# A change to a kernel

A Trainium2 kernel in raw Bass. Each change is traced through the code before it is run; then its result is given, and at the end why.

## The inputs

From the reference program:

~~~python
kernel_name = 'mk_perceiver_d2_seqx_r8_4f14db'
~~~

The reference program's inputs, by name, type and shape:

~~~text
x: float32 [1, 128, 512]
ctx_4096: float32 [1, 2048, 512]
L0_xattn_Wq: float32 [512, 4096]
L0_xattn_Wk: float32 [512, 512]
L0_xattn_Wv: float32 [512, 512]
L0_xattn_Wo: float32 [4096, 512]
L0_attn_wq_a: float32 [128, 512]
L0_attn_q_a_ln_w: float32 [128]
L0_attn_wq_b: float32 [4096, 128]
L0_attn_wkv_a: float32 [96, 512]
L0_attn_kv_a_ln_w: float32 [32]
L0_attn_wkv_b: float32 [6144, 32]
L0_attn_wo: float32 [512, 4096]
L0_ffn_gate_w: float32 [513, 3]
L0_ffn_gate_b: float32 [3]
L0_ffn_w1: float32 [3, 512, 512]
L0_ffn_b1: float32 [3, 512]
L0_ffn_w2: float32 [3, 512, 512]
L0_ffn_b2: float32 [3, 512]
L1_xattn_Wq: float32 [512, 4096]
L1_xattn_bq: float32 [4096]
L1_xattn_Wkv: float32 [512, 2048]
L1_xattn_bkv: float32 [2048]
L1_xattn_Wo: float32 [4096, 512]
L1_xattn_bo: float32 [512]
L1_attn_in_proj_w: float32 [18560, 512]
L1_attn_conv_w: float32 [10240, 1, 4]
L1_attn_conv_b: float32 [10240]
L1_attn_dt_bias: float32 [128]
L1_attn_A_log: float32 [128]
L1_attn_D: float32 [128]
L1_attn_norm_w: float32 [8192]
L1_attn_out_proj_w: float32 [512, 8192]
L1_ffn_weight: float32 [512, 512]
L1_ffn_bias: float32 [512]
L1_ffn_gate_w: float32 [8, 512]
L1_ffn_in_channel_scale: float32 [8, 512]
L1_ffn_out_channel_scale: float32 [8, 512]
~~~

## The kernel

This version passes the check below. Parts that the changes do not touch are left out, as marked.

~~~python
import math
from contextlib import ExitStack
import concourse.bass as bass
from concourse import mybir
ALU = mybir.AluOpType
ACT = mybir.ActivationFunctionType
AX = mybir.AxisListType
F32 = mybir.dt.float32
F32R = mybir.dt.float32r
P = 128
TOK = 128
D = 512
DC = D // P
CTX = 2048
# ... lines 15 to 21 left out
class Tally:
    def __init__(self, before=()):
        self.before, self.count = dict(before), {}
    def add(self, name, by=1):
        self.count[name] = self.count.get(name, 0) + by
    def local(self, name):
        return self.count.get(name, 0)
# ... lines 29 to 48 left out
SLOTS = 17
SCORE_BANKS = 2
OUT_BANKS, MAX_BANK, WORK_BANKS = (2, 3), 4, (5, 6, 7)
DELAY = 2
POOL_TILES = 11
def attention_plan(layer, tiles, per_kv, per_pair):
    chunks, value_steps = (tiles + 3) // 4, (tiles + 1) // 2
    def keys(c):
        return [("K", c)], [("KOUT", c)]
    def values(k, g):
        return [("V", k)], [("VOUT", k, g)]
    def both(pair):
        return pair[0] + pair[1]
    def first_queries():
        return [("QA", 0), ("QB", 0), ("QC", 0), ("QCOL", 0), ("QHI", 0), ("QLO", 0)]
# ... lines 64 to 74 left out
    def opening(between):
        plan = []
        for k in range(tiles):
# ... lines 78 to 94 stand in the diff
        between[5] = [("WK",)]
        plan += opening(between)
    plan += boundary(-1, 0, [])
    for g in range(GROUPS):
# ... lines 99 to 103 left out
        for i in range(tiles + DELAY):
# ... lines 105 to 107 left out
            if i == 1 and ahead:
                plan += [("QHI", h), ("QLO", h)]
            if i == 2 and new_values:
                plan += [("WV",)]
            if new_keys and i % 4 == 0 and i // 4 < chunks:
                fill, out = keys(i // 4)
                plan += fill
                evictions += out
            if next_values and i >= 3 and i % 2 == 1:
                fill, out = values(next_values.pop(0), g)
                plan += fill
                evictions += out
            if g and i == 2:
                plan += [("WO", g - 1, 2), ("WO", g - 1, 3), ("XADD",)]
            if i == 14 and h + 1 < GROUPS and (h + 1) % per_kv == 0:
                plan += [("WK",)]
            if scored:
                plan += [("S", h, k)]
            if i < tiles:
                plan += [("EXP", g, i)]
            if scored:
                plan += [("KEEP", h, k)]
            if i + 1 < tiles:
                plan += [("SUB", g, i + 1)]
            if scored:
                plan += [("MAX", h, k)]
            if 1 <= i <= tiles:
                plan += [("SUM", g, i - 1)] if ahead or i <= POOL_TILES else []
                plan += [("PV", g, i - 1)]
                plan += [] if ahead or i <= POOL_TILES else [("COL", g, i - 1)]
            if g and i == 1:
                plan += [("WOA", g - 1, 0), ("WO", g - 1, 1)]
            plan += evictions
        if ahead:
            plan += boundary(g, h, [e for k in next_values for e in both(values(k, g))])
        else:
            plan += [("HOLD", g), ("COLS", g), ("INV", g), ("SPREAD", g), ("OUT", g)]
            plan += [("WOA", g, 0)] + [("WO", g, j) for j in (1, 2, 3)] + [("XADD",)]
# ... lines 146 to 152 stand in the diff
    "WV": {"wv_hi": 2, "wv_lo": 2},
    "QA": {"work": 1, "q_part": 1},
    "QB": {"q_part": 1},
# ... lines 156 to 159 left out
    "K": {"work": 1, "k_full": 1},
    "KOUT": {"k_hi": 1, "k_lo": 1},
    "V": {"work": 1, "v_full": 1},
    "VOUT": {"v_out": 1},
# ... lines 164 to 182 left out
ITEMS = {"WK": 1, "WV": 2, "QA": 4, "WOA": 1, "WO": 1}
STEPS = {
# ... lines 185 to 194 stand in the diff
                  ("f_scaled", 1), ("f_biased", 1), ("f_y", 1), ("f_x_sum", 1)],
    "pool_steps": [("m_cleared", 2), ("m_spread", 6), ("m_cpad_clear", 1), ("m_cpad_ready", 4)],
# ... lines 197 to 205 left out
def build(nc, a, out):
# ... lines 207 to 217 left out
    with ExitStack() as ctx:
        sems = {}
        def sem(name):
            name = SHARED.get(name, (name, 0))[0]
            if name not in sems:
                sems[name] = ctx.enter_context(nc.semaphore(name))
            return sems[name]
        def reach(name, times=1):
            return sem(name), SHARED.get(name, (name, 0))[1] + times
        banks = ctx.enter_context(nc.psum_tensor("banks", [P, 8, 512], F32))
        PV_BANK = 7
        const = place("const", [P, C_WIDTH])
        ident = const[:, C_IDENT:C_IDENT + P]
        ones = const[:, C_ONES:C_ONES + P]
        x = place("x", [TOK, D])
        xlnT = place("xlnT", [P, DC, TOK])
# ... lines 234 to 236 left out
        xln = rows
        where[0] += P * 4
        shared = where[0]
        KMAX = CTX + TOK
        ctx_hi = place("ctx_hi", [P, DC, KMAX], F32R)
        ctx_lo = place("ctx_lo", [P, DC, KMAX], F32R)
        attn_base = where[0]
        values = place("values", [P, 17, 256])
        where[0] = attn_base + 2 * 17 * 256 * 4
        k_base = where[0]
        k_hi = place("k_hi", [P, KMAX], F32R)
        k_lo = place("k_lo", [P, KMAX], F32R)
        scores_base = where[0]
        scores = place("scores", [P, SLOTS, 512])
# ... lines 251 to 259 left out
        wk_hi = place("wk_hi", [P, DC, P], F32R)
        wk_lo = place("wk_lo", [P, DC, P], F32R)
# ... lines 262 to 351 left out
        def ln_dve(dve, n):
            nc.vector.bn_stats(ln[:, 0:6], x[:]).then_inc(sem("ln_stats"), 1)
            dve.wait_ge(*reach("ln_stats", n + 1))
            nc.vector.bn_aggr(ln[:, 6:8], ln[:, 0:6]).then_inc(sem("ln_aggr"), 1)
            dve.wait_ge(*reach("ln_aggr", n + 1))
            nc.vector.tensor_scalar(ln[:, 8:9], ln[:, 7:8], EPS, None, ALU.add).then_inc(sem("ln_var"), 1)
            rsqrt_dve(dve, ln[:, 8:9], ln[:, 9:10], ln[:, 11:12])
            nc.vector.tensor_scalar(xln[:], x[:], ln[:, 6:7], ln[:, 9:10], ALU.subtract,
                                    ALU.mult).then_inc(sem("xln_ready"), 1)
# ... lines 361 to 374 left out
            dve.wait_ge(*reach("root_step", 3 * n + 3))
        def ln_pool(pool, n):
            rsqrt_pool(pool, "ln_var", n + 1, ln[:, 8:9], ln[:, 9:10])
        def ln_act(act, n):
            act.wait_ge(*reach("xln_turned", n + 1))
            nc.scalar.activation(xlnT[:], banks[:, PV_BANK, :], ACT.Copy).then_inc(sem("xlnT_ready"), 1)
        def ln_pe_turn(pe, n):
            pe.wait_ge(*reach("xln_ready", n + 1))
            for c in range(DC):
                mm = pe.transpose(banks[:, PV_BANK, c * P:(c + 1) * P], xln[:, c * P:(c + 1) * P], ident)
            mm.then_inc(sem("xln_turned"), 1)
        def ln_pe(pe, n):
            ln_pe_turn(pe, n)
            pe.wait_ge(*reach("xlnT_ready", n + 1))
        def three_passes(pe, dst, pairs, start=True, stop=True):
            for n, (w_hi, w_lo, m_hi, m_lo) in enumerate(pairs):
                pe.matmul(dst, w_hi, m_hi, start=start and n == 0, stop=False)
                pe.matmul(dst, w_hi, m_lo, start=False, stop=False)
# ... lines 393 to 415 stand in the diff
            return ap.unsqueeze(2).broadcast_to([P, n, w])
        def flat(ap):
# ... lines 418 to 421 left out
                               start=start and h == 0, stop=stop and h == 3)
            return mm
# ... lines 424 to 429 stand in the diff
                self.before = before.totals() if before else {}
                items = sum(by * self.before.get(kind, 0) for kind, by in ITEMS.items())
                self.slot_before = [(items + RING - 1 - s) // RING for s in range(RING)]
            def sem(self, name):
                return sem("x_" + name)
            def item(self, t, number=0):
                n = sum(by * t.local(kind) for kind, by in ITEMS.items()) + number
# ... lines 437 to 442 left out
            def walk(self, visit, early=None):
                tally = Tally(self.before)
                for n, e in enumerate(self.plan):
# ... lines 446 to 452 left out
            def work_bank(self, t):
                return WORK_BANKS[t.local("work") % len(WORK_BANKS)]
            def key_part(self, c):
                return c * 512, min(512, self.tiles * P - c * 512)
            def sync(self, sp):
                L = self.layer
                Wk, Wv = a[f"Wk{L}"], a[f"Wv{L}"]
# ... lines 460 to 466 stand in the diff
                        sp.dma_start(rows[:], a["bo1"].broadcast_to([P, D])).then_inc(sem("bo_in"), 16)
                def load(src, user, value):
# ... lines 469 to 475 left out
                    between(n + 1)
                def visit(e, t):
                    n = t.local(e[0])
                    if e[0] == "WK":
                        load(Wk[:, n * P:(n + 1) * P], "wk_lo", t.at("wk_lo") + 1)
                    elif e[0] == "WV":
# ... lines 482 to 486 left out
                    elif e[0] in ("WOA", "WO"):
                        g, j = e[1:]
                        if (g, j) == (GROUPS - 1, 0):
                            if L == 0:
                                mla_first_loads(sp)
                            else:
                                sp.wait_ge(self.sem("k_full"), t.at("k_full"))
# ... lines 494 to 500 left out
            def pe(self, pe):
# ... lines 502 to 508 left out
                def ring_item(t, number):
                    weights, landed = self.item(t, number)
                    pe.wait_ge(*landed)
# ... lines 512 to 521 stand in the diff
                        dst = self.q_bank
                        w = [ring_item(t, c if kind == "QA" else c - 4) for c in range(DC)]
                        for h in {"QA": (0, 1), "QB": (2,), "QC": (3,)}[kind]:
                            for c in range(DC):
                                mm = pe.matmul(dst[:, h * P:(h + 1) * P], w[c][:, h * P:(h + 1) * P], xlnT[:, c, :],
                                               start=(c == 0), stop=(c == 3))
                        mm.then_inc(self.sem("q_part"), 1)
                    elif kind == "K":
                        c = e[1]
                        out = t.at("k_full") + 1
                        dst = bank_for(self.work_bank(t), "k_lo", out)
                        key_done[c] = out
                        if c == 0:
# ... lines 535 to 544 stand in the diff
                        value_done[e[1]] = out
# ... lines 546 to 552 stand in the diff
                                              [(ctx_hi[:, d, k], ctx_lo[:, d, k], wv_hi[:, d, :], wv_lo[:, d, :])
                                               for d in range(DC)])
                        mm.then_inc(self.sem("v_full"), 1)
                    elif kind == "S":
                        tile, u = e[2], self.unit(e)
                        dst = bank_for(u % SCORE_BANKS, "s_max", t.at("s_max") + 1)
# ... lines 559 to 561 left out
                        k = slice(tile * P, (tile + 1) * P)
                        three_passes(pe, dst, [(k_hi[:, k], k_lo[:, k], q_hi[:], q_lo[:])]
                                     ).then_inc(self.sem("s_full"), 1)
                    elif kind == "TURN":
                        dst = bank_for(self.work_bank(t), "m_neg", t.at("m_neg") + 1)
                        pe.wait_ge(self.sem("s_max"), t.at("s_max"))
                        for h in range(4):
                            mm = pe.transpose(dst[:, h * P:(h + 1) * P], top[:, h * P:(h + 1) * P], ident)
                        mm.then_inc(self.sem("m_turned"), 1)
                    elif kind == "ROW":
                        pe.wait_ge(self.sem("m_diag"), t.at("m_diag"))
                        if t.local("ROW"):
                            pe.wait_ge(self.sem("subs"), t.at("subs"))
                        pe.matmul(banks[:, MAX_BANK, :], ones, flat(diag[:]), start=True, stop=True
                                  ).then_inc(self.sem("m_row"), 1)
                    elif kind == "PV":
                        g, tile = e[1:]
                        u = self.unit(e)
                        pe.wait_ge(self.sem("exps"), self.before.get("exps", 0) + u + 1)
# ... lines 581 to 585 left out
                        pe.matmul(banks[:, OUT_BANKS[g % 2], :], values[:, tile, kv * P:(kv + 1) * P],
                                  scores[:, u % SLOTS, :], start=(tile == 0), stop=(tile == self.tiles - 1)
                                  ).then_inc(self.sem("pv"), 1)
                    elif kind == "COL":
# ... lines 590 to 592 left out
                        column_sums(pe, g, scores[:, self.unit(e) % SLOTS, :], tile == POOL_TILES, False)
# ... lines 594 to 599 left out
                    elif kind == "SPREAD":
                        dst = bank_for(self.work_bank(t), "scaled", t.at("scaled") + 1)
                        pe.wait_ge(self.sem("e_diag"), t.at("e_diag"))
                        pe.matmul(dst, ones, flat(diag_sum[:]), start=True, stop=True).then_inc(self.sem("e_row"), 1)
                    elif kind in ("WOA", "WO"):
                        j = e[2]
                        if kind == "WOA":
                            self.x_bank = bank_for(self.work_bank(t), "x_sum", t.at("x_sum") + 1)
                            if self.layer == 0:
                                pe.wait_ge(self.sem("scaled"), t.at("scaled"))
                            else:
                                pe.wait_ge(self.sem("heads_out"), t.local("OUT"))
                        w = ring_item(t, 0)
                        pe.matmul(self.x_bank, heads[:, j, :], w, start=(j == 0), stop=(j == 3)
                                  ).then_inc(self.sem("wo_part"), 1)
                self.walk(visit)
            def act(self, act, early=None):
# ... lines 617 to 624 stand in the diff
                        weights, landed = self.item(t)
                        act.wait_ge(*landed)
                        if t.local("K"):
                            act.wait_ge(self.sem("k_full"), t.at("k_full"))
                        nc.scalar.activation(wk_hi[:].rearrange("p c n -> p (c n)"), weights,
                                             ACT.Copy).then_inc(self.sem("wk_hi"), 1)
                    elif kind == "WV":
                        if t.local("V"):
                            act.wait_ge(self.sem("v_full"), t.at("v_full"))
                        for h in range(2):
                            weights, landed = self.item(t, h)
                            act.wait_ge(*landed)
                            nc.scalar.activation(wv_hi[:, 2 * h:2 * h + 2, :].rearrange("p c n -> p (c n)"), weights,
                                                 ACT.Copy).then_inc(self.sem("wv_hi"), 1)
                    elif kind == "QHI":
                        act.wait_ge(self.sem("q_col"), t.at("q_col"))
                        if t.local("S"):
                            act.wait_ge(self.sem("s_full"), t.at("s_full"))
                        nc.scalar.activation(q_hi[:], rows[:], ACT.Copy).then_inc(self.sem("q_hi"), 1)
                    elif kind == "K":
                        self.key_bank = bank
                    elif kind == "V":
                        self.value_bank = bank
                    elif kind == "KOUT":
                        o, w = self.key_part(e[1])
                        act.wait_ge(self.sem("k_full"), t.at("k_full"))
                        if t.local("S"):
                            act.wait_ge(self.sem("s_full"), t.at("s_full"))
                        if self.layer == 0:
                            nc.scalar.activation(k_hi[:, o:o + w], self.key_bank[:, 0:w], ACT.Copy
                                                 ).then_inc(self.sem("k_hi"), 1)
                        else:
                            kv = t.local("KOUT") // 4
                            nc.scalar.activation(k_hi[:, o:o + w], self.key_bank[:, 0:w], ACT.Identity,
                                                 bias=bias_k[:, kv:kv + 1]).then_inc(self.sem("k_hi"), 1)
                    elif kind == "VOUT":
# ... lines 661 to 663 left out
                        if g >= 0:
                            act.wait_ge(self.sem("pv"), self.before.get("pv", 0) + g * self.tiles + 2 * k + n)
                        nc.scalar.activation(values[:, 2 * k:2 * k + n, :].rearrange("p t n -> p (t n)"),
                                             self.value_bank[:, 0:256 * n], ACT.Copy).then_inc(self.sem("v_out"), 1)
                    elif kind == "KEEP":
                        u = self.unit(e)
                        act.wait_ge(self.sem("s_full"), t.at("s_full"))
                        if u >= SLOTS:
                            act.wait_ge(self.sem("pv"), self.before.get("pv", 0) + u - SLOTS + 1)
                            act.wait_ge(self.sem("sums"), self.before.get("sums", 0) + u - SLOTS + 1)
                        nc.scalar.activation(scores[:, u % SLOTS, :], banks[:, u % SCORE_BANKS, :],
                                             ACT.Copy).then_inc(self.sem("s_kept"), 1)
                    elif kind == "EXP":
                        s = scores[:, self.unit(e) % SLOTS, :]
                        act.wait_ge(self.sem("subs"), self.before.get("subs", 0) + self.unit(e) + 1)
                        nc.scalar.activation(s, s, ACT.Exp).then_inc(self.sem("exps"), 1)
                    elif kind == "HOLD":
# ... lines 681 to 683 left out
                        nc.scalar.activation(flat(heads[:]), banks[:, OUT_BANKS[e[1] % 2], :], ACT.Copy
                                             ).then_inc(self.sem("held"), 1)
                self.walk(visit, early)
            def dve(self, dve, early=None):
                def minus(out, in0, hi):
                    return nc.vector.tensor_tensor(out, in0, hi.bitcast(F32), ALU.subtract)
                def visit(e, t):
# ... lines 691 to 696 stand in the diff
                        ctx_dve_block(dve, e[1])
                    elif kind == "WK":
                        dve.wait_ge(self.sem("wk_hi"), t.at("wk_hi") + 1)
                        minus(wk_lo[:].rearrange("p c n -> p (c n)"), self.item(t)[0],
                              wk_hi[:].rearrange("p c n -> p (c n)")).then_inc(self.sem("wk_lo"), 1)
                    elif kind == "WV":
# ... lines 703 to 709 left out
                    elif kind == "QCOL":
                        g = e[1]
                        if self.layer == 1 and g == 0:
# ... lines 713 to 717 left out
                        if self.layer == 0:
# ... lines 719 to 729 left out
                    elif kind == "K":
# ... lines 731 to 733 left out
                    elif kind == "KOUT":
# ... lines 735 to 739 left out
                        else:
                            kv = t.local("KOUT") // 4
                            nc.vector.scalar_tensor_tensor(
                                k_lo[:, o:o + w], self.key_bank[:, 0:w], bias_k[:, kv:kv + 1],
                                k_hi[:, o:o + w].bitcast(F32), ALU.add, ALU.subtract).then_inc(self.sem("k_lo"), 1)
                    elif kind == "MAX":
                        u = self.unit(e)
                        dve.wait_ge(self.sem("s_kept"), self.before.get("s_kept", 0) + u + 1)
# ... lines 748 to 767 left out
                    elif kind == "SUB":
# ... lines 769 to 772 left out
                        dve.wait_ge(self.sem("s_kept"), self.before.get("s_kept", 0) + u + 1)
                        nc.vector.tensor_tensor(s, s, banks[:, MAX_BANK, :], ALU.add).then_inc(self.sem("subs"), 1)
# ... lines 775 to 786 left out
                    elif kind == "OUT":
                        g = e[1]
                        dst = flat(heads[:])
# ... lines 790 to 806 left out
                if not early:
                    dve.wait_ge(self.sem("x_sum"), self.before.get("x_sum", 0) + GROUPS)
            def pool(self, pool):
                def visit(e, t):
                    if e[0] == "SUM":
                        u = self.unit(e)
                        pool.wait_ge(self.sem("exps"), self.before.get("exps", 0) + u + 1)
# ... lines 814 to 860 left out
        def mla_pe(pe):
# ... lines 862 to 876 left out
            def q_up(n):
                if n == 0:
                    pe.wait_ge(*reach("m_aT_ready", 1))
# ... lines 880 to 894 left out
            def scores(n):
# ... lines 896 to 902 left out
            def turn_probs(n):
# ... lines 904 to 906 left out
                for h in range(4):
                    mm = pe.transpose(banks[:, 5, h * P:(h + 1) * P], m_p[:, n % 3, h, :], ident)
# ... lines 909 to 925 left out
            pe.wait_ge(*reach("m_spread", 6))
            absorbed(0)
            products(1)
            pe.wait_ge(*reach("xln_ready", 2))
            for c in range(DC):
                mm = pe.transpose(banks[:, PV_BANK, c * P:(c + 1) * P], xln[:, c * P:(c + 1) * P], ident)
            mm.then_inc(sem("xln_turned"), 1)
            products(1)
            pe.wait_ge(*reach("xlnT_ready", 2))
            pe.wait_ge(*reach("m_wa_in", 96))
            for c in range(DC):
                mm = pe.matmul(banks[:, 0, 0:224], xlnT[:, c, :], m_wa[:, c, :], start=(c == 0), stop=(c == 3))
# ... lines 938 to 940 left out
            pe.wait_ge(*reach("m_a_ready", 1))
            pe.transpose(banks[:, 1, 0:P], m_a[:, 0:P], ident)
            pe.transpose(banks[0:96, 1, P:2 * P], m_a[:, P:224], ident).then_inc(sem("m_aT_full"), 1)
# ... lines 944 to 946 left out
            for n in range(QUADS + 2):
# ... lines 948 to 955 left out
                if n < QUADS:
                    scores(n)
# ... lines 958 to 963 left out
        def mla_act(act):
            def absorbed(half):
                act.wait_ge(*reach("m_wabs_full", half + 1))
                nc.scalar.activation(m_wabs[:, 512 * half:512 * (half + 1)], banks[:, 2 + half, :],
                                     ACT.Copy).then_inc(sem("m_wabs"), 1)
# ... lines 969 to 972 left out
            def nope(n):
# ... lines 974 to 976 left out
                nc.scalar.activation(m_q[:, n % 2, :, 64:96], heads_of(banks[:, 2, 256:384]),
                                     ACT.Copy).then_inc(sem("m_nope"), 1)
# ... lines 979 to 981 left out
            nc.scalar.activation(m_rot[:, 0], banks[:, 0, 0:P], ACT.Square,
                                 accum_out=ln[:, 12:13]).then_inc(sem("m_sq"), 1)
            nc.scalar.activation(m_rot[:, 1, 0, :], banks[:, 0, P:P + 32], ACT.Square,
                                 accum_out=ln[:, 13:14]).then_inc(sem("m_sq"), 1)
# ... lines 986 to 990 left out
            nc.scalar.activation(m_aT[64:96, 1, :], banks[64:96, 1, P:2 * P], ACT.Copy,
                                 scale=m_lnw[64:96, 1:2]).then_inc(sem("m_aT_ready"), 1)
# ... lines 993 to 995 left out
            for n in range(QUADS + 2):
                if n >= 2:
                    act.wait_ge(*reach("m_u_full", n - 1))
                    nc.scalar.activation(m_u[:, n - 2, :], banks[:, 0, 0:P], ACT.Copy).then_inc(sem("m_u_ready"), 1)
                if n < QUADS:
# ... lines 1001 to 1003 left out
                    nc.scalar.activation(m_qT[0:96, n % 2, :], banks[0:96, 3, :],
                                         ACT.Copy).then_inc(sem("m_qT_ready"), 1)
                if n + 1 < QUADS:
                    nope(n + 1)
                if 0 <= n - 1 < QUADS:
# ... lines 1009 to 1011 left out
                    nc.scalar.activation(m_pT[:, (n - 1) % 2, :], banks[:, 5, :],
                                         ACT.Copy).then_inc(sem("m_pT_ready"), 1)
# ... lines 1014 to 1029 left out
        def mla_dve(dve):
            dve.wait_ge(*reach("m_sq", 2))
            nc.vector.tensor_scalar(ln[:, 14:15], ln[:, 12:13], 1.0 / 128, RMS_EPS, ALU.mult, ALU.add)
            nc.vector.tensor_scalar(ln[:, 15:16], ln[:, 13:14], 1.0 / 32, RMS_EPS, ALU.mult,
                                    ALU.add).then_inc(sem("m_var"), 1)
            dve.wait_ge(*reach("m_var", 1))
# ... lines 1036 to 1038 left out
            rotate(dve, banks[:, 0, 160:224:2].unsqueeze(1), banks[:, 0, 161:224:2].unsqueeze(1),
                   m_a[:, 128:160].unsqueeze(1), m_a[:, 160:192].unsqueeze(1), 1, 0).then_inc(sem("m_a_ready"), 1)
            dve.wait_ge(*reach("m_a_ready", 1))
# ... lines 1042 to 1049 left out
            for n in range(QUADS + 1):
# ... lines 1051 to 1060 left out
                if n < QUADS:
# ... lines 1062 to 1064 left out
                    nc.vector.scalar_tensor_tensor(
                        m_p[:, n % 3], heads_of(banks[:, 7, :]), MLA_SCALE,
                        per_head(const[:, C_CAUSAL:C_CAUSAL + P], 4, P), ALU.mult, ALU.add).then_inc(sem("m_masked"), 1)
# ... lines 1068 to 1071 left out
            nc.vector.tensor_tensor(x[:], x[:], banks[:, 1, :], ALU.add).then_inc(sem("m_x_sum"), 1)
            dve.wait_ge(*reach("m_x_sum", 1))
# ... lines 1074 to 1088 left out
        def mla_pool(pool):
            pool.wait_ge(*reach("m_a_ready", 1))
# ... lines 1091 to 1102 left out
        def moe_sync(sp):
            def second(e):
                sp.dma_start(e_w2[:, e], a["e_w2"][e].rearrange("(c p) n -> p c n", p=P)).then_inc(sem(f"e_w2_in{e}"), 16)
# ... lines 1106 to 1111 left out
            sp.wait_ge(*reach("m_x_sum", 1))
        def moe_pe(pe):
            for e in range(3):
                pe.wait_ge(sem(f"e_w1_in{e}"), 16)
                for f in range(DC):
                    for c in range(DC):
                        mm = pe.matmul(banks[:, 3 + e, f * P:(f + 1) * P], e_w1[:, e, c, f * P:(f + 1) * P],
                                       xlnT[:, c, :], start=(c == 0), stop=(c == 3))
# ... lines 1120 to 1124 left out
            for c in range(DC):
                pe.matmul(banks[:, 1, 0:3], xlnT[:, c, :], e_gw[:, c, 0:3], start=(c == 0), stop=False)
            pe.matmul(banks[:, 1, 0:3], ones[0:1, :], e_row[0:1, 4:7], start=False, stop=False)
            pe.wait_ge(*reach("e_ratio", 1))
# ... lines 1129 to 1135 stand in the diff
                if e == 0:
                    pe.wait_ge(*reach("e_b2_in", 16))
                pe.matmul(banks[:, bank, :], ones[0:1, :], e_b2[0:1, e * D:(e + 1) * D],
# ... lines 1139 to 1143 left out
        def moe_act(act):
            act.wait_ge(*reach("xln_ready", 3))
            nc.scalar.activation(e_act[:, 0].rearrange("p c n -> p (c n)"), xln[:], ACT.Abs,
                                 accum_out=e_s[:, 0:1]).then_inc(sem("e_abs"), 1)
            ln_act(act, 2)
            act.wait_ge(*reach("e_small_in", 64))
            act.wait_ge(*reach("e_abs", 1))
# ... lines 1151 to 1158 left out
            nc.scalar.activation(e_s[:, 8:11], banks[:, 1, 0:3], ACT.Exp, bias=e_s[:, 5:6],
                                 accum_out=e_s[:, 6:7]).then_inc(sem("e_exp"), 1)
            hidden(1)
            hidden(2)
        def moe_dve(dve):
# ... lines 1164 to 1169 left out
            dve.wait_ge(*reach("e_abs", 1))
# ... lines 1171 to 1181 left out
            dve.wait_ge(*reach("e_exp", 1))
# ... lines 1183 to 1269 left out
        def ssm_pe(pe):
# ... lines 1271 to 1346 left out
            pe.transpose(banks[:, 2, 0:P], s_acumT[:], ident).then_inc(sem("s_acum_full"), 1)
# ... lines 1348 to 1371 left out
        def ssm_act(act):
            act.wait_ge(*reach("s_dt_full", 1))
            nc.scalar.activation(s_dt[:, 4, :], banks[:, 0, 0:P], ACT.Abs).then_inc(sem("s_dt_abs"), 1)
            act.wait_ge(*reach("s_dt_abs", 1))
# ... lines 1376 to 1436 left out
            def split_gate(b):
# ... lines 1438 to 1441 left out
                for h in range(2):
                    nc.scalar.activation(gate_hi[:, 2 * h:2 * h + 2, :], s_w[:, n % NSLOT, 2 * h:2 * h + 2, :],
                                         ACT.Copy).then_inc(sem("gate_hi"), 1)
            nc.scalar.activation(xT_hi[:], xlnT[:], ACT.Copy).then_inc(sem("s_xT_hi"), 1)
# ... lines 1446 to 1448 left out
            nc.scalar.activation(s_acumT[:], banks[:, 1, 0:P], ACT.Copy).then_inc(sem("s_acumT_ready"), 1)
# ... lines 1450 to 1510 left out
        def ssm_dve(dve):
# ... lines 1512 to 1546 left out
            def silu(m, dst=None):
                dve.wait_ge(*reach("s_conv_tanh", m + 1))
                if dst is None:
                    dst = s_chan[:, m % 2]
# ... lines 1551 to 1637 left out
        def ffn_pe(pe):
# ... lines 1639 to 1643 left out
            pe.transpose(banks[0:8, 1, 0:P], f_r[:, 8:16], ident).then_inc(sem("f_rT_full"), 1)
# ... lines 1645 to 1657 left out
        def ffn_act(act):
# ... lines 1659 to 1662 left out
            nc.scalar.activation(f_rT[:], banks[0:8, 1, 0:P], ACT.Copy).then_inc(sem("f_rT_ready"), 1)
            act.wait_ge(*reach("f_scales", 2))
            nc.scalar.activation(f_os[:], banks[:, 3, :], ACT.Copy).then_inc(sem("f_os_ready"), 1)
            act.wait_ge(*reach("f_xT_full", 1))
            act.wait_ge(*reach("f_sign_ready", 1))
            nc.scalar.activation(f_xT[:].rearrange("p c n -> p (c n)"), banks[:, 4, :],
                                 ACT.Copy).then_inc(sem("f_xT_ready"), 1)
        def ffn_dve(dve):
# ... lines 1671 to 1679 left out
            nc.vector.tensor_tensor(f_xs[:], xln[:], banks[:, 2, :], ALU.mult).then_inc(sem("f_scaled"), 1)
# ... lines 1681 to 1687 left out
            nc.vector.tensor_tensor(x[:], x[:], f_os[:], ALU.add).then_inc(sem("f_x_sum"), 1)
        block = ctx.enter_context(nc.Block())
# ... lines 1690 to 1696 stand in the diff
            sp.dma_start(bias_q[:], a["bq1"]).then_inc(sem("biases_in"), 16)
            sp.dma_start(bias_k[:], a["bkv1"][:, 0:8]).then_inc(sem("biases_in"), 16)
# ... lines 1699 to 1704 left out
        @block.gpsimd
        def _(pool):
# ... lines 1707 to 1712 left out
            rsqrt_pool(pool, "m_var", 1, ln[:, 14:16], ln[:, 16:18])
# ... lines 1714 to 1717 left out
            ln_pool(pool, 4)
            ssm_pool(pool)
# ... lines 1720 to 1727 stand in the diff
            moe_pe(pe)
            cross[1].pe(pe)
            ln_pe(pe, 4)
            ssm_pe(pe)
            ln_pe(pe, 5)
# ... lines 1733 to 1740 stand in the diff
            act.wait_ge(*reach("biases_in", 48))
            cross[1].act(act, early=False)
            ln_act(act, 4)
            ssm_act(act)
            ln_act(act, 5)
# ... lines 1746 to 1755 stand in the diff
            ln_dve(dve, 2)
            moe_dve(dve)
            ln_dve(dve, 3)
            dve.wait_ge(*reach("biases_in", 48))
            cross[1].dve(dve, early=False)
            ln_dve(dve, 4)
            ssm_dve(dve)
            ln_dve(dve, 5)
# ... lines 1764 to 1777 left out
def _layout(np, i):
    c = np.ascontiguousarray
    i = {k: np.asarray(v) for k, v in i.items()}
    ar = {
        "x": c(i["x"][0]),
        "ctxT": c(i["ctx_4096"][0].T),
        "const": _constants(np),
# ... lines 1785 to 1827 left out
~~~

## The check

Each version is built for the chip and then run in the instruction-level simulator with its race detector on. The run must end, and the outputs must be finite and agree with the reference within bounds. A version can fail by a data race, a semaphore race, a deadlock, NaN or inf, wrong values, a read of memory that it has not written, or a refusal by the build. The simulator fills memory that was never written with NaN and refuses most reads of bytes that still belong to an earlier tile.

## Change 1, to the kernel above

~~~diff
--- before.py
+++ after.py
@@ -78,17 +78,18 @@
             plan += [("S", 0, k), ("KEEP", 0, k), ("MAX", 0, k)] + between.get(k, [])
         return plan
     if layer == 0:
-        plan = [("WK",), ("CTX", 0), ("WV",), ("CTX", 1)]
-        plan += both(keys(0)) + first_queries()[:4] + both(values(0, -1)) + first_queries()[4:] + both(values(1, -1))
+        plan = [("WK",), ("CTX", 0), ("WV",), ("K", 0), ("NORM",), ("KOUT", 0), ("CTX", 1), ("V", 0), ("XTURN",),
+                ("XOUT",), ("VOUT", 0, -1), ("V", 1), ("TURNED",)]
+        plan += first_queries()[:3] + [("VOUT", 1, -1), ("LATENT",), ("CTX", 2)] + first_queries()[3:]
         between = {}
         for c in range(4):
-            between[4 * c - 1] = ([("CTX", c + 2)] if c < 2 else []) + both(keys(c + 1))
+            between[4 * c - 1] = both(keys(c + 1)) + ([("CTX", 3)] if c == 0 else [])
             between[4 * c] = both(values(2 * c + 2, -1))
             if c < 3:
                 between[4 * c + 1] = both(values(2 * c + 3, -1))
         plan += between[-1] + opening(between)
     else:
-        plan = [("WK",), ("WV",)] + both(keys(0)) + [("NORM",)] + both(values(0, -1)) + [("TURNED",)]
+        plan = [("WK",), ("WV",)] + both(keys(0)) + [("XTURN",), ("XOUT",)] + both(values(0, -1)) + [("TURNED",)]
         plan += first_queries() + both(keys(1))
         fills = [values(1, -1), keys(2), values(2, -1), keys(3)] + [values(k, -1) for k in range(3, value_steps)]
         between = {k: both(fill) for k, fill in zip((0, 1, 3, 4, 6, 8, 10, 12, 14), fills)}
@@ -146,7 +147,10 @@
     return plan
 SIGNALS = {
     "CTX": {},
+    "LATENT": {},
     "NORM": {},
+    "XTURN": {},
+    "XOUT": {},
     "TURNED": {},
     "COL": {},
     "WK": {"wk_hi": 1, "wk_lo": 1},
@@ -185,10 +189,13 @@
     "pe_steps": [("m_latent", 1), ("m_aT_full", 1), ("e_means", 1), ("e_logits", 1), ("e_chosen", 1),
                  ("s_dt_full", 1), ("s_cb_full", 2), ("f_logits", 1), ("f_rT_full", 1), ("f_scales", 2),
                  ("f_xT_full", 1), ("f_out_full", 1)],
-    "act_steps": [("m_sq", 2), ("m_aT_ready", 1), ("e_abs", 1), ("e_exp", 1), ("s_dt_abs", 1),
+    "act_steps": [("latent_hi", 1), ("m_sq", 2), ("m_aT_ready", 1), ("e_abs", 1), ("e_exp", 1), ("s_dt_abs", 1),
                   ("s_dt_exp", 1), ("s_a_exp", 1), ("s_dt_ln", 1),
                   ("f_sign_ready", 1), ("f_exp", 1), ("f_rT_ready", 1), ("f_os_ready", 1), ("f_xT_ready", 1)],
-    "dve_steps": [("m_var", 1), ("m_a_ready", 1), ("m_x_sum", 1),
+    "early_loads0": [("ctx_part1", 16), ("e_w2_in0", 16)],
+    "early_loads1": [("ctx_part2", 16), ("e_w2_in1", 16)],
+    "early_loads2": [("ctx_part3", 16), ("e_w2_in2", 16)],
+    "dve_steps": [("latent_lo", 1), ("m_var", 1), ("m_a_ready", 1), ("m_x_sum", 1),
                   ("e_weighed", 1), ("e_ratio", 1), ("e_neg_max", 1), ("e_choice", 1), ("e_x_sum", 1),
                   ("bq_scaled", 1), ("bo_added", 1), ("s_dt_u", 1), ("s_cb_ready", 2),
                   ("f_neg_max", 1), ("f_inv", 1), ("f_routing", 1),
@@ -393,23 +400,40 @@
                 mm = pe.matmul(dst, w_lo, m_hi, start=False, stop=stop and n == len(pairs) - 1)
             return mm
         def ctx_load(sp, n):
-            sp.dma_start(scores[:, 4 * n:4 * n + 4, :], a["ctxT"][:, 512 * n:512 * (n + 1)]
-                         .rearrange("(c p) n -> p c n", p=P)).then_inc(sem(f"ctx_in{n}"), 16)
-        def ctx_act(act):
+            if n:
+                sp.dma_start(scores[:, 4 * n:4 * n + 4, :], a["ctxT"][:, 512 * n:512 * (n + 1)]
+                             .rearrange("(c p) n -> p c n", p=P)).then_inc(sem(f"ctx_in{n}"), 16)
+                return
+            for c in range(DC):
+                sp.dma_start(scores[:, c, :], a["ctxT"][c * P:(c + 1) * P, 0:512]
+                             ).then_inc(sem(f"ctx_part{c}" if c else "ctx_in0"), 16)
+        def latent_act(act):
             act.wait_ge(*reach("xlnT_ready", 1))
-            nc.scalar.activation(ctx_hi[:, :, CTX:KMAX], xlnT[:], ACT.Copy).then_inc(sem("ctx_hi"), 1)
+            nc.scalar.activation(ctx_hi[:, :, CTX:KMAX], xlnT[:], ACT.Copy).then_inc(sem("latent_hi"), 1)
+        def latent_dve(dve):
+            dve.wait_ge(*reach("latent_hi", 1))
+            nc.vector.tensor_tensor(ctx_lo[:, :, CTX:KMAX], xlnT[:], ctx_hi[:, :, CTX:KMAX].bitcast(F32),
+                                    ALU.subtract).then_inc(sem("latent_lo"), 1)
         def ctx_act_block(act, n):
-            act.wait_ge(sem(f"ctx_in{n}"), 16)
-            nc.scalar.activation(ctx_hi[:, :, 512 * n:512 * (n + 1)], scores[:, 4 * n:4 * n + 4, :], ACT.Copy).then_inc(sem("ctx_hi"), 1)
-        def ctx_dve(dve):
-            dve.wait_ge(*reach("ctx_hi", 1))
-            nc.vector.tensor_tensor(ctx_lo[:, :, CTX:KMAX], xlnT[:], ctx_hi[:, :, CTX:KMAX].bitcast(F32),
-                                    ALU.subtract).then_inc(sem("ctx_lo"), 1)
+            if n:
+                act.wait_ge(sem(f"ctx_in{n}"), 16)
+                nc.scalar.activation(ctx_hi[:, :, 512 * n:512 * (n + 1)], scores[:, 4 * n:4 * n + 4, :], ACT.Copy
+                                     ).then_inc(sem("ctx_hi"), 1)
+                return
+            for c in range(DC):
+                act.wait_ge(*reach(f"ctx_part{c}" if c else "ctx_in0", 16))
+                nc.scalar.activation(ctx_hi[:, c, 0:512], scores[:, c, :], ACT.Copy).then_inc(sem("ctx_hi"), 1)
         def ctx_dve_block(dve, n):
-            dve.wait_ge(*reach("ctx_hi", n + 2))
-            k = slice(512 * n, 512 * (n + 1))
-            nc.vector.tensor_tensor(ctx_lo[:, :, k], scores[:, 4 * n:4 * n + 4, :], ctx_hi[:, :, k].bitcast(F32),
-                                    ALU.subtract).then_inc(sem("ctx_lo"), 1)
+            if n:
+                dve.wait_ge(*reach("ctx_hi", DC + n))
+                k = slice(512 * n, 512 * (n + 1))
+                nc.vector.tensor_tensor(ctx_lo[:, :, k], scores[:, 4 * n:4 * n + 4, :], ctx_hi[:, :, k].bitcast(F32),
+                                        ALU.subtract).then_inc(sem("ctx_lo"), 1)
+                return
+            for c in range(DC):
+                dve.wait_ge(*reach("ctx_hi", c + 1))
+                nc.vector.tensor_tensor(ctx_lo[:, c, 0:512], scores[:, c, :], ctx_hi[:, c, 0:512].bitcast(F32),
+                                        ALU.subtract).then_inc(sem("ctx_lo"), 1)
         def per_head(ap, n, w):
             return ap.unsqueeze(1).broadcast_to([P, n, w])
         def per_column(ap, n, w):
@@ -424,6 +448,7 @@
         class Cross:
             def __init__(self, layer, before=None):
                 self.layer = layer
+                self.norm = (0, 3)[layer]
                 self.tiles, self.per_kv, self.per_pair = ((17, 2, 4), (16, 1, 2))[layer]
                 self.plan = attention_plan(layer, self.tiles, self.per_kv, self.per_pair)
                 self.Wq, self.Wo = a[f"Wq{layer}"], a[f"Wo{layer}"]
@@ -460,7 +485,9 @@
                 used = []
                 def between(n):
                     if L == 0:
-                        for block in {1: (0,), 4: (1,), 7: (2, 3)}.get(n, ()):
+                        if n == 3:
+                            sp.dma_start(const[:], a["const"]).then_inc(sem("const_in"), 16)
+                        for block in {1: (0,), 3: (1,), 7: (2, 3)}.get(n, ()):
                             ctx_load(sp, block)
                     elif n == RING:
                         sp.wait_ge(*reach("xlnT_ready", 4))
@@ -512,10 +539,12 @@
                     return weights
                 def visit(e, t):
                     kind = e[0]
-                    if kind == "NORM":
-                        ln_pe_turn(pe, 3)
+                    if kind == "XTURN":
+                        if self.layer == 0:
+                            pe.wait_ge(*reach("const_in", 16))
+                        ln_pe_turn(pe, self.norm)
                     elif kind == "TURNED":
-                        pe.wait_ge(*reach("xlnT_ready", 4))
+                        pe.wait_ge(*reach("xlnT_ready", self.norm + 1))
                     elif kind in ("QA", "QB", "QC"):
                         if kind == "QA":
                             self.q_bank = bank_for(self.work_bank(t), "q_col", t.at("q_col") + 1)
@@ -535,10 +564,16 @@
                             pe.wait_ge(self.sem("wk_lo"), t.at("wk_lo"))
                         o, w = self.key_part(c)
                         if self.layer == 0 and t.local("K") < 5:
-                            pe.wait_ge(*reach("ctx_lo", c + 2 if c < 4 else 1))
-                        three_passes(pe, dst[:, 0:w],
-                                     [(wk_hi[:, d, :], wk_lo[:, d, :], ctx_hi[:, d, o:o + w], ctx_lo[:, d, o:o + w])
-                                      for d in range(DC)]).then_inc(self.sem("k_full"), 1)
+                            if c < 4:
+                                pe.wait_ge(*reach("ctx_lo", DC + c if c else 1))
+                            else:
+                                pe.wait_ge(*reach("latent_lo", 1))
+                        for d in range(DC):
+                            if self.layer == 0 and d and t.local("K") == 0:
+                                pe.wait_ge(*reach("ctx_lo", d + 1))
+                            mm = three_passes(pe, dst[:, 0:w], [(wk_hi[:, d, :], wk_lo[:, d, :], ctx_hi[:, d, o:o + w],
+                                                                 ctx_lo[:, d, o:o + w])], start=(d == 0), stop=(d == 3))
+                        mm.then_inc(self.sem("k_full"), 1)
                     elif kind == "V":
                         out = t.at("v_full") + 1
                         dst = bank_for(self.work_bank(t), "v_out", out)
@@ -546,7 +581,10 @@
                         if e[1] == 0:
                             pe.wait_ge(self.sem("wv_lo"), t.at("wv_lo"))
                         if self.layer == 0 and t.local("V") < 9:
-                            pe.wait_ge(*reach("ctx_lo", e[1] // 2 + 2 if e[1] < 8 else 1))
+                            if e[1] < 8:
+                                pe.wait_ge(*reach("ctx_lo", DC + e[1] // 2))
+                            else:
+                                pe.wait_ge(*reach("latent_lo", 1))
                         for n, tile in enumerate(range(2 * e[1], min(2 * e[1] + 2, self.tiles))):
                             k = slice(tile * P, (tile + 1) * P)
                             mm = three_passes(pe, dst[:, n * 256:(n + 1) * 256],
@@ -617,8 +655,10 @@
                 def visit(e, t):
                     kind = e[0]
                     bank = banks[:, self.work_bank(t), :]
-                    if kind == "NORM":
-                        ln_act(act, 3)
+                    if kind == "XOUT":
+                        ln_act(act, self.norm)
+                    elif kind == "LATENT":
+                        latent_act(act)
                     elif kind == "CTX":
                         ctx_act_block(act, e[1])
                     elif kind == "WK":
@@ -691,6 +731,12 @@
                     kind = e[0]
                     bank = banks[:, self.work_bank(t), :]
                     if kind == "NORM":
+                        dve.wait_ge(*reach("x_in", 16))
+                        ln_dve(dve, 0)
+                        dve.wait_ge(*reach("const_in", 16))
+                    elif kind == "LATENT":
+                        latent_dve(dve)
+                    elif kind == "XOUT" and self.layer == 1:
                         nc.vector.tensor_scalar(bias_q[:], bias_q[:], ATT_SCALE, None, ALU.mult
                                                 ).then_inc(sem("bq_scaled"), 1)
                     elif kind == "CTX":
@@ -1129,7 +1175,7 @@
             pe.matmul(banks[:, 1, 0:3], ratio_row, e_row[0:1, 0:3], start=False, stop=True).then_inc(sem("e_logits"), 1)
             for e in range(3):
                 pe.wait_ge(*reach("e_hidden", 4 * (e + 1)))
-                pe.wait_ge(sem(f"e_w2_in{e}"), 16)
+                pe.wait_ge(*reach(f"e_w2_in{e}", 16))
                 bank = (6, 7, 3)[e]
                 for f in range(DC):
                     pe.matmul(banks[:, bank, :], e_act[:, e, f, :], e_w2[:, e, f, :], start=(f == 0), stop=False)
@@ -1690,7 +1736,6 @@
         @block.sync
         def _(sp):
             sp.dma_start(x[:], a["x"]).then_inc(sem("x_in"), 16)
-            sp.dma_start(const[:], a["const"]).then_inc(sem("const_in"), 16)
             cross[0].sync(sp)
             mla_sync(sp)
             moe_sync(sp)
@@ -1720,8 +1765,6 @@
             ln_pool(pool, 5)
         @block.tensor
         def _(pe):
-            pe.wait_ge(*reach("const_in", 16))
-            ln_pe(pe, 0)
             cross[0].pe(pe)
             mla_pe(pe)
             ln_pe(pe, 2)
@@ -1733,8 +1776,6 @@
             ffn_pe(pe)
         @block.scalar
         def _(act):
-            ln_act(act, 0)
-            ctx_act(act)
             cross[0].act(act)
             mla_act(act)
             moe_act(act)
@@ -1746,10 +1787,6 @@
             ffn_act(act)
         @block.vector
         def _(dve):
-            dve.wait_ge(*reach("x_in", 16))
-            dve.wait_ge(*reach("const_in", 16))
-            ln_dve(dve, 0)
-            ctx_dve(dve)
             cross[0].dve(dve)
             ln_dve(dve, 1)
             mla_dve(dve)
~~~

### Trace

1. The diff in its order, with no judgement.
 - `attention_plan`: the layer 0 opening becomes WK, CTX0, WV, K0, NORM, KOUT0, CTX1, V0, XTURN, XOUT, VOUT0, V1, TURNED, QA, QB, QC, VOUT1, LATENT, CTX2, then the remaining queries. CTX3 goes into `between[-1]`. Layer 1 gets XTURN and XOUT where NORM stood.
 - `SIGNALS`: LATENT, XTURN and XOUT are empty.
 - Shared semaphores: `latent_hi` in `act_steps`, `latent_lo` in `dve_steps`, and three `early_loads` pairing `ctx_partN` with `e_w2_in`.
 - `ctx_load`, `ctx_act_block`, `ctx_dve_block`: block 0 is cut into four pieces. The latent part gets functions of its own.
 - `Cross`: `self.norm` is 0 or 3. `sync` loads `const` at item 3 and ctx block 1 at item 3.
 - PE: XTURN and TURNED; new `ctx_lo` counts for K and V; K0 waits piece by piece.
 - ACT: XOUT, LATENT. DVE: NORM, LATENT, and XOUT for layer 1.
 - `moe_pe`: the wait goes through `reach`. The block prologues lose the const load and the norm 0 calls.

2. Context counts. `ctx_hi` gains 4 in block 0 (pieces c=0..3), then 5, 6, 7 for blocks 1, 2, 3. DVE waits `c + 1` = 1..4, then `DC + n` = 5, 6, 7. `ctx_lo` rises the same way. K0 waits 1 before d=0, then 2, 3, 4 before d=1..3. K1 waits 5, K3 waits 7. V0 and V1 wait `DC + e[1] // 2` = 4, V2 waits 5, V7 waits 7. Each count covers the block that is read, and ACT and DVE both take the blocks in plan order 0, 1, 2, 3. K4 and V8 read the latent columns and wait on `latent_lo`. These counts close.

3. Pieces of block 0: each writes `scores[:, c, :]`, and piece c has its own semaphore (`ctx_in0`, `ctx_part1..3`), so two DMAs in flight do not share one. This heeds the warning in the Trainium skill's DMA page, which says that early engine completions of one DMA can fill another's count on a shared semaphore. `[:, c, 0:512]` against `[:, c, :]` is 128 x 512 on both sides.

4. Does sharing `ctx_part1` with `e_w2_in0` break a count? ACT waits 16 for the former through `reach`. `e_w2_in0` follows with base 16, so its wait becomes 32, and `moe_pe` now uses `reach`. The `e_w2` loads are issued in `moe_sync`, after `cross[0].sync` and `mla_sync`. The lines that hold them back are partly left out; no fault shows.

5. Does the staged block still stand in `scores` when KEEP writes there? KEEP of tile 0 follows S of tile 0, which needs K0's output and therefore `ctx_lo` at 4. Slot 4 is written for tile 4, whose keys come from K1, which waited for `ctx_lo` at 5. Slot 15 belongs to tile 15, in key chunk 3, behind `ctx_lo` at 7. Closed by those waits.

6. `const` and `x`. PE's first use of `ident` is in XTURN, behind `pe.wait_ge(*reach("const_in", 16))`. DVE waits `const_in` after `ln_dve(dve, 0)`. `x` is covered by the `x_in` wait ahead of `bn_stats`. `ln_dve` writes `xln` (the `rows` buffer) and signals `xln_ready`, for which `ln_pe_turn` waits.

7. Can the opening stop for ever? PE's K0 needs `wk_lo` and `ctx_lo`, both of which DVE produces before NORM. XTURN needs `xln_ready` from NORM, and DVE reaches NORM without KOUT0. XOUT on ACT needs `xln_turned`; ahead of it stand KOUT0 (needs `k_full`) and CTX1 (needs its DMA). TURNED needs XOUT. No cycle shows in the printed lines.

8. PSUM banks of the new opening. `work_bank` is `WORK_BANKS[t.local("work") % 3]` with banks (5, 6, 7), and K, V and QA add one `work` each.
 - K0: work 0, bank 5.
 - V0: work 1, bank 6.
 - XTURN: `banks[:, PV_BANK, ...]` with `PV_BANK = 7`, no `work` counted.
 - V1: work 2, bank 7.
 - QA: work 3, bank 5.
 The visit must see the count before its own entry is added, since the code forms outputs as `t.at("v_full") + 1`.

9. Does anything keep V1 off bank 7 until XOUT has read it? The reader is `nc.scalar.activation(xlnT[:], banks[:, PV_BANK, :], ACT.Copy).then_inc(sem("xlnT_ready"), 1)`. PE's wait for it is in TURNED: `pe.wait_ge(*reach("xlnT_ready", self.norm + 1))`. In the plan TURNED comes after `("V", 1)`. Between XTURN and V1, PE has no entry of its own: XOUT is ACT's and VOUT0 is evacuation.
 V1's printed waits are the `wv_lo` wait only for `e[1] == 0`, and `ctx_lo` at 4. K0 already met the latter before its last chunk. Neither depends on XOUT.

10. Could `bank_for` supply the wait? Its body is left out and unchanged. It is called with the bank, the signal that will release it and that signal's count. XTURN never calls it and writes `PV_BANK` directly, so bank 7 has no recorded holder from the turn. V1 is also the first work user of bank 7 in layer 0, so no earlier `v_out` or `k_lo` stands for it. Layer 1 stays sound: K0 takes bank 5, XTURN bank 7, V0 bank 6, TURNED waits, and only then QA takes bank 7. The old layer 0 finished `ln_pe`, with its `xlnT_ready` wait, before any work bank was used.

11. Walk of the overlap. PE finishes the four transposes and increments `xln_turned`, then starts V1: two tiles, each 4 x 3 matmuls into columns 0:256 and 256:512 of bank 7. ACT starts its copy of all 512 columns only after `xln_turned`, and possibly later still if it waits in CTX1 for its DMA. Nothing orders the read against the matmul writes. The Trainium skill's PSUM page says that a TensorE write and a ScalarE read on the same bank and quadrant at once raise a collision and that the reader mostly gets wrong data. Even without overlap in time, V1 may overwrite the transposed latent before ACT copies it.

12. Remaining places. LATENT reads `xlnT` behind `xlnT_ready` at 1, and `latent_dve` waits `latent_hi`. QA reads `xlnT` after TURNED. Scaling of `bias_q` in layer 1 moves from NORM to XOUT, behind the `biases_in` wait of 48. No further fault is found.

13. Weighing: counts, staging slots and progress close. The unordered pair is PE's V1 write of bank 7 against ACT's XOUT read of bank 7, and it arises on every schedule because no printed wait links them. A race detector should report it before any value is compared. The forecast is a data race on PSUM bank 7 in the layer 0 opening; the reservation is the unseen `bank_for`.

Verdict before the run: it fails with a data race (chance of passing: 5 in 100).

### Result

The version failed with a data race.

~~~text
PsumBankConflict: PSUM bank conflict (core 0): Activation READ(banks) and the earlier PE WRITE(banks) both use PSUM bank 7, partitions 0-31, and nothing orders them: the earlier instruction is PE instruction #45 and engine Activation is only synchronized with PE instructions through #40.
Prior Instruction I-1694 :  PE Matmult out=[dt.float32@banks_set+3584:[[4096, 128], [1, 256]]] in=[dt.float32r@wv_lo_70_set+256:[[1024, 128], [1, 256]], dt.float32r@ctx_hi_55_set+2432:[[8704, 128], [1, 128]]] start_tensor_calc=False stop_tensor_calc=False tile_size=(128, 128) tile_position=(0, 0) 
Current Instruction I-8081 : ACT Activation wait:S[xln_turned]>=1 out=[dt.float32@xlnT_51_set:[[512, 128], [1, 512]]] in=[dt.float32@banks_set+3584:[[4096, 128], [1, 512]], 0, 1, 0] func=ActivationFunctionType.Copy  update:S[xlnT_ready]++1
~~~

## Trying a fix

Step 9 found this: PE instruction #45, I-1694, is a V1 matmul writing bank 7, and I-8081 is XOUT's read, synchronized with PE only through #40. V1 must follow `xlnT_ready`; placing `("TURNED",)` ahead of it supplies that order. Layer 1 already has it.

~~~diff
--- before.py
+++ after.py
@@ -80,5 +80,5 @@
     if layer == 0:
         plan = [("WK",), ("CTX", 0), ("WV",), ("K", 0), ("NORM",), ("KOUT", 0), ("CTX", 1), ("V", 0), ("XTURN",),
-                ("XOUT",), ("VOUT", 0, -1), ("V", 1), ("TURNED",)]
+                ("XOUT",), ("VOUT", 0, -1), ("TURNED",), ("V", 1)]
         plan += first_queries()[:3] + [("VOUT", 1, -1), ("LATENT",), ("CTX", 2)] + first_queries()[3:]
         between = {}
~~~

PE now waits for `xlnT_ready` at 1 before the first V1 matmul, so ACT's read of bank 7 is complete. No count moves, since `TURNED` signals nothing. XOUT needs KOUT0, CTX1 and the turn, none of which needs V1, so no cycle arises. The remaining risk is a fault hidden behind the first one, likely in the shared `early_loads` semaphores or in left-out lines; it weighs little. Chance of passing: 86 in 100.

The patched version passed the check.

The pass confirms that holding V1 until the copy has landed removes the conflict, and the check finds no second fault behind it; the patched version was not run on a chip. The patch cures the fault. It gives up the overlap of V1 with XOUT and with the work that ACT has ahead of XOUT, KOUT0 and CTX1, for which V1 now waits as well. Placing norm 0 in a bank outside `WORK_BANKS`, in `ln_act` and `ln_pe_turn` alike, would be another place to mend; that is not proven here.

## Why change 1 failed

The deciding rule is from the Trainium skill's page "PSUM — Partial Sum Buffer": two engines must be kept apart per bank and quadrant, whatever the addresses. Before the change, `ln_pe(pe, 0)` ran ahead of `cross[0].pe(pe)`, and its `xlnT_ready` wait protected the copy from every work-bank matmul. V1 could also overwrite the latent before the copy. The order is missing on a chip as well, where the change was not run.

The trace in hindsight. Steps 8 and 9 decided it, and both hold: work count 2 gives bank 7, and TURNED's wait came after V1. The message settles step 10's doubt about the left-out `bank_for`: no wait there ordered V1 with the copy. It confirms the missing order of step 11, but not an overlap in time or wrong data.



Step 4 rested on left-out lines around the `e_w2` loads. The patched version passed with those lines and the shared `early_loads` counts unchanged.

To carry over. When a plan moves the wait for a PSUM reader past later matmuls, work out which rotating bank each matmul in the gap takes and compare it with the bank and quadrants that the reader uses, also where the code names that bank by a fixed number, as `PV_BANK` does here, instead of taking it through the rotation.
